# A change to a kernel

A Trainium2 kernel in raw Bass. Each change is traced through the code before it is run; then its result is given, and at the end why.

## The inputs

The reference program's inputs, by name, type and shape:

~~~text
L0_attn_inputs: float32 [8, 512, 256]
L0_attn_W_qkv: float32 [256, 4096]
L0_attn_W_out: float32 [2048, 256]
L0_ffn_alpha: float32 []
L0_ffn_w_gate: float32 [256, 8]
L0_ffn_b_gate: float32 [8]
L0_ffn_W1m: float32 [256, 1024]
L0_ffn_b1m: float32 [1024]
L0_ffn_W2m: float32 [1024, 256]
L0_ffn_b2m: float32 [256]
L0_ffn_W1e: float32 [8, 256, 1024]
L0_ffn_b1e: float32 [8, 1024]
L0_ffn_W2e: float32 [8, 1024, 256]
L0_ffn_b2e: float32 [8, 256]
L1_attn_W_write: float32 [256, 256]
L1_attn_W_read: float32 [256, 256]
L1_attn_decay: float32 [4]
L1_attn_log_alpha: float32 [4]
L1_ffn_g1: float32 [256]
L1_ffn_g2: float32 [256]
L1_ffn_wq: float32 [256, 256]
L1_ffn_wk: float32 [256, 64]
L1_ffn_wv: float32 [256, 64]
L1_ffn_wo: float32 [256, 256]
L1_ffn_gate: float32 [256, 4]
L1_ffn_w1: float32 [4, 256, 768]
L1_ffn_w2: float32 [4, 768, 256]
L1_ffn_w3: float32 [4, 256, 768]
~~~

## The kernel

This version passes the check below. Parts that the changes do not touch are left out, as marked.

~~~python
from contextlib import ExitStack
import concourse.bass as bass
import numpy as np
from concourse import mybir
F32 = mybir.dt.float32
F32R = mybir.dt.float32r
U32 = mybir.dt.uint32
ALU = mybir.AluOpType
ACT = mybir.ActivationFunctionType
AX = mybir.AxisListType
ds = bass.ds
P = 128
B, S, D = 8, 512, 256
KT = D // P
TT = S // P
# ... lines 16 to 18 left out
KVH = 16
HD = 64
def hold(ctx, nc, spent=None):
    def sb(name, shape, dt=F32):
        return ctx.enter_context(nc.sbuf_tensor(name, shape, dt))
    def ps(name, shape=(P, 512)):
        return ctx.enter_context(nc.psum_tensor(name, list(shape), F32))
    def sem(name):
        held = ctx.enter_context(nc.semaphore(name))
        if spent is not None:
# ... lines 29 to 41 left out
def layernorm_phase(nc, x_dram, ident, xh, xl, xsum, acc, w_gate, b_gate, alpha, row_sb, coef_sb, spent):
    XR = 3
    with ExitStack() as ctx:
        sb, ps, sem = hold(ctx, nc, spent)
# ... lines 46 to 108 left out
        def _(dve):
# ... lines 110 to 132 left out
            count = [0]
            def link(ins):
                count[0] += 1
                ins.then_inc(chain, 1)
                dve.wait_ge(chain, count[0])
# ... lines 138 to 165 left out
        def _(act):
# ... lines 167 to 181 left out
            for n in range(B):
# ... lines 183 to 185 left out
                for k in range(KT):
                    act.activation(xh[:, k, n * S:n * S + S], xT_ps[n % 3][k][:], ACT.Copy,
# ... lines 188 to 210 left out
def network_phase(nc, x_dram, w1_all, w2_all, b1_all, b2_all, ident, rows, coef, w1_early, w2_early, early_loaded,
                  xh_dram, xl_dram, acc, x1_dram, spent):
    R = B * NF
    with ExitStack() as ctx:
        sb, ps, sem = hold(ctx, nc)
# ... lines 216 to 321 left out
        def _(pool):
            def split_high(count, par, m):
# ... lines 324 to 351 left out
        def _(act):
# ... lines 353 to 358 left out
            for m in range(LEAD):
                raw, high, _ = pieces(0, m)[0]
                act.activation(high, raw, ACT.Copy).then_inc(w1_first, 1)
            with act.Fori(0, B // 2) as pair:
                for bp in range(2):
                    b = pair * 2 + bp
                    for f in range(NF):
                        par = (bp * NF + f) % 2
                        for m in range(MT):
# ... lines 368 to 378 left out
                            act.activation(hh[:, slot, :], hidden[:, slot, :], ACT.Copy,
# ... lines 380 to 384 left out
        def _(dve):
            def first_low(m, which, count):
                dve.wait_ge(count, m + 1)
# ... lines 388 to 394 left out
            def split_low(count, par, m):
                dve.wait_ge(w_high, count)
# ... lines 397 to 432 left out
                            dve.wait_ge(h_high, U + 1)
                            if m == 0:
                                dve.wait_ge(coef_set, r + 1)
                            if m == 2:
                                dve.wait_ge(h_low, U + SLOTS)
                                dve.tensor_copy(coef_now[:, 1 - par:2 - par], coef[:, ds((r + 1) % R, 1)])\
                                    .then_inc(coef_set, 1)
                            dve.scalar_tensor_tensor(out=hl[:, slot, :], in0=hidden[:, slot, :],
                                                     scalar=coef_now[:, par:par + 1], in1=hh[:, slot, :].bitcast(F32),
                                                     op0=ALU.mult, op1=ALU.subtract).then_inc(h_low, 1)
                            split_low(U + (LEAD + 1), par if m < MT - LEAD else 1 - par, (m + LEAD) % MT)
                            if f == 0 and m == 3:
                                mix(b, (b + (B - 1)) % B)
                            if f == 0 and m in (5, 7):
                                add(b, (m - 5) // 2)
            mix(B, B - 1)
            add(B, 0)
            add(B, 1)
        @block.tensor
        def _(pe):
            pe.sem_inc(unit_done, SLOTS)
            def hidden_sums(U, pair, c):
                c_round, m = c // MT % (2 * NF), c % MT
                par, bp = c_round % 2, c_round // NF
                if c % (NF * MT) == 0:
                    pe.wait_ge(x_loaded[bp % 2], pair * 32 + (c // (2 * NF * MT) * 32 + 32))
                pe.wait_ge(w_low, U + 1)
                w = slice(m * P, m * P + P)
                for i, (weight, x) in enumerate([(w1h, xh), (w1l, xh), (w1h, xl)]):
                    for k in range(KT):
                        ins = pe.matmul(h_ps[c % SLOTS][:], weight[par][:, k, w], x[bp][:, k, :],
                                        start=(i == 0 and k == 0), stop=(i == 2 and k == KT - 1))
                ins.then_inc(hid_ready, 1)
            def output_sums(U, c):
                c_round, m = c // MT, c % MT
                par, bp, f = c_round % 2, c_round // NF, c_round % NF
                if c < LEAD // 2:
                    pe.wait_ge(w2_rest, c + 1)
                elif c < LEAD:
                    pe.wait_ge(w2_last, c - LEAD // 2 + 1)
                pe.wait_ge(h_low, U + (SLOTS + 1))
                for k in range(KT):
                    w = slice(k * P, k * P + P)
                    for i, (weight, h) in enumerate([(w2h, hh), (w2l, hh), (w2h, hl)]):
                        ins = pe.matmul(o_ps[bp][k][:], weight[par][:, m, w], h[:, c % SLOTS, :],
                                        start=(f == 0 and m == 0 and i == 0),
                                        stop=(f == NF - 1 and m == MT - 1 and i == 2))
                ins.then_inc(unit_done, 1)
            def turn(b, half):
                if half == 0:
                    pe.wait_ge(mixed, b + 1)
                else:
                    pe.wait_ge(added, b * 2 + 1)
                for i in range(2):
                    for k in range(KT):
                        at = (2 * half + i) * P
                        ins = pe.transpose(z_ps[:, i * D + k * P:i * D + k * P + P], zT[:, k, at:at + P], ident[:])
                ins.then_inc(z_turned, 1)
            hidden_sums(0, 0, 0)
            hidden_sums(1, 0, 1)
            with pe.Fori(0, B // 2) as pair:
                for c in range(2 * NF * MT):
                    U = pair * (2 * NF * MT) + c
                    hidden_sums(pair * (2 * NF * MT) + (c + 2), pair, c + 2)
                    output_sums(U, c)
                    if c % (NF * MT) in (4, 6):
                        turn(pair * 2 + c // (NF * MT), (c % (NF * MT) - 4) // 2)
            turn(B, 0)
            turn(B, 1)
def head_attention_phase(nc, w_heads, wo_heads, slopes, ident, xh, xl, acc, xh_dram, xl_dram, row_sb, coef_sb,
                         rows_dram, coef_dram, rows, coef, w1_all, w2_all, w1_early, w2_early, early_loaded, spent):
    with ExitStack() as ctx:
        sb, ps, sem = hold(ctx, nc, spent)
        rel = sb("at_rel", [P, S])
        slope_sb = sb("at_slope", [P, 2 * KVH])
        bias = sb("at_bias", [P, 2, S])
        w_raw = [sb(f"at_w_raw{i}", [P, KT, 256]) for i in range(2)]
        wo_raw = [sb(f"at_wo_raw{i}", [P, D]) for i in range(2)]
        wh, wl = (sb(f"at_w{x}", [P, KT, 256], F32R) for x in "hl")
# ... lines 512 to 518 stand in the diff
        pT = [sb(f"at_pT{i}", [P, 2, TT, S]) for i in range(2)]
        nmax = sb("at_nmax", [P, 2 * TT])
        total = sb("at_total", [P, 2 * TT])
        recip = sb("at_recip", [P, 2 * TT])
        oh = [sb(f"at_oh{i}", [P, S], F32R) for i in range(2)]
        ol = [sb(f"at_ol{i}", [P, S], F32R) for i in range(2)]
        s_ps = [ps(f"at_s_ps{i}") for i in range(2)]
        t_ps = [ps(f"at_t_ps{i}") for i in range(2)]
        o_ps = ps("at_o_ps")
        m_ps = [ps(f"at_m_ps{i}") for i in range(3)]
        w_loaded = [sem("at_w_loaded0"), sem("at_w_loaded1")]
        slope_loaded = sem("at_slope_loaded")
        spilled = sem("at_spilled")
        gate_out = sem("at_gate_out")
        gate_back = sem("at_gate_back")
        k_copied = [sem("at_k_copied0"), sem("at_k_copied1")]
        consts = sem("at_consts")
        w_split = sem("at_w_split")
        wo_split = sem("at_wo_split")
        w_chain = sem("at_w_chain")
        scaled = sem("at_scaled")
        proj = sem("at_proj")
        scored = sem("at_scored")
        turned = sem("at_turned")
        summed = sem("at_summed")
        q_high = sem("at_q_high")
        k_high = sem("at_k_high")
        vT_out = sem("at_vT_out")
        exped = sem("at_exped")
        o_high = sem("at_o_high")
        odd_out = sem("at_odd_out")
        even_out = sem("at_even_out")
        biased = sem("at_biased")
        masked = sem("at_masked")
        recips = sem("at_recips")
        proj_out = sem("at_proj_out")
        o_low = sem("at_o_low")
        zeroed = sem("at_zeroed")
        pool_ticks, dve_ticks, pe_ticks = sem("at_pool_ticks"), sem("at_dve_ticks"), sem("at_pe_ticks")
        block = ctx.enter_context(nc.Block())
        def block_of(j):
            return (j + TT - 1) % TT
        def turned_half(half):
            return t_ps[half][:].rearrange("p (h k q) -> p h k q", h=2, q=HD)
        def turned_at(j):
            qt = block_of(j)
            return slice(qt % 2 if qt < 2 else 0, (qt % 2 if qt < 2 else 0) + qt + 1)
        def score_at(j):
            first = P if block_of(j) == 1 else 0
            return slice(first, first + (block_of(j) + 1) * P)
        def kv_count(n):
            return n * 5 + (-3)
        def q_count(n):
            return n * 5 + (-2)
        def v_count(n):
            return n * 5 + 1
        def out_count(n, m):
            return n * 5 + (15 - m)
        PAIRS = B // 2
        @block.sync
        def _(sp):
            sp.dma_start(slope_sb[:], slopes).then_inc(slope_loaded, 16)
            for i in range(2):
                sp.dma_start(w_raw[i][:], w_heads[i]).then_inc(w_loaded[i], 16)
# ... lines 583 to 591 stand in the diff
            copy_k(4, 1)
            sp.wait_ge(gate_out, 32)
            sp.dma_start(rows[:], rows_dram.rearrange("(a b) f -> a (b f)", a=1)).then_inc(gate_back, 16)
            sp.dma_start(coef[:], coef_dram.rearrange("(a b) f -> a (b f)", a=1).broadcast_to([P, B * NF]))\
                .then_inc(gate_back, 16)
            sp.wait_ge(gate_back, 32)
            row = sp.value_load(rows[0:1, 0:1], min_val=0, max_val=E0)
            sp.dma_start(w1_early[:], w1_all[ds(row, 1)].rearrange("e (k p) h -> p (e k) h", p=P)).then_inc(early_loaded, 16)
            sp.dma_start(w2_early[:], w2_all[ds(row, 1), 0:HID // 2].rearrange("e (m p) d -> p (e m) d", p=P))\
                .then_inc(early_loaded, 16)
            with sp.Fori(0, KVH // 2) as jj:
                for jp in range(2):
                    j = jj * 2 + jp
                    with sp.Fori(0, PAIRS) as pair:
                        for par in range(2):
                            copy_k(kv_count(j * B + pair * 2 + (par + 2)), par)
                    to, half = ((xh_dram, xh), (xl_dram, xl))[jp]
                    sp.dma_start(to[:, :, ds(jj * S, S)], half[:, :, ds(jj * S, S)].bitcast(F32)).then_inc(spilled, 16)
                    sp.wait_ge(w_split, j + 1)
                    sp.wait_ge(wo_split, j + 1)
                    sp.dma_start(w_raw[jp][:], w_heads[ds((j + 2) % KVH, 1)].rearrange("a p k n -> p (a k) n"))\
                        .then_inc(w_loaded[jp], 16)
                    sp.dma_start(wo_raw[jp][:], wo_heads[ds((j + 2) % KVH, 1)].rearrange("a p n -> p (a n)"))\
                        .then_inc(w_loaded[jp], 16)
            sp.wait_ge(early_loaded, 32)
# ... lines 617 to 623 stand in the diff
                      allow_small_or_imprecise_dtypes=True).then_inc(consts, 1)
            pool.wait_ge(consts, 1)
            pool.affine_select(out=rel[:], in_=rel[:], compare_op=ALU.is_ge, fill=BIG, base=S - P,
                               pattern=[[-1, S]], channel_multiplier=1).then_inc(consts, 1)
            def split(hi, lo, raw, n):
                pool.tensor_scalar(hi, raw, 1.0, 1.0, ALU.mult, ALU.mult).then_inc(w_chain, 1)
                pool.wait_ge(w_chain, n + 1)
                return pool.tensor_tensor(lo, raw, hi.bitcast(F32), ALU.subtract)
            def scale(t, j):
                wait_alone(pool, recips, t * TT + (j + 1), pool_ticks)
                for u in (2 * j, 2 * j + 1):
                    p = p_sb[:, u, 0:(block_of(j) + 1) * P]
                    pool.tensor_scalar(p, p, recip[:, u:u + 1], 1.0, ALU.mult, ALU.mult).then_inc(scaled, 1)
            def body(t):
                scale(t, 3)
                for j in range(3):
                    scale(t + 1, j)
            pool.wait_ge(w_loaded[0], 32)
            split(wh[:], wl[:], w_raw[0][:], 0).then_inc(w_split, 1)
            for j in range(3):
                scale(0, j)
            with pool.Fori(0, KVH // 2) as jj:
                for jp in range(2):
                    j = jj * 2 + jp
                    body(j * B)
                    pool.wait_ge(proj, j * (5 * B) + out_count(-1, 0))
                    wait_alone(pool, w_loaded[jp], jj * 32 + 32, pool_ticks)
                    split(woh[:], wol[:], wo_raw[jp][:], j * 2 + 1).then_inc(wo_split, 1)
                    body(j * B + 1)
                    with pool.Fori(1, PAIRS - 1) as pair:
                        for par in range(2):
                            body(j * B + pair * 2 + par)
                    pool.wait_ge(proj, j * (5 * B) + q_count(B - 1))
                    wait_alone(pool, w_loaded[1 - jp], (jj + jp) * 32 + 32, pool_ticks)
                    split(wh[:], wl[:], w_raw[1 - jp][:], j * 2 + 2).then_inc(w_split, 1)
                    body(j * B + (B - 2))
                    body(j * B + (B - 1))
        @block.scalar
        def _(act):
# ... lines 663 to 673 stand in the diff
                act.wait_ge(masked, n * 8 + (u + 3))
                act.activation(p_sb[:, u, 0:N], p_sb[:, u, 0:N], ACT.Exp, bias=nmax[:, u:u + 1],
                               scale=-1.0, accum_out=total[:, u:u + 1]).then_inc(exped, 1)
            def turn_out(n, j, par):
                qt = block_of(j)
                act.wait_ge(turned, n * TT + (3 if j == 1 else j + 1))
                act.activation(pT[par][:, :, 0:qt + 1, qt * P + HD:qt * P + P], turned_half(1)[:, :, turned_at(j), :],
                               ACT.Copy).then_inc(odd_out, 1)
            def take_o(n, par):
# ... lines 683 to 691 stand in the diff
            with act.Fori(0, KVH * B // 2) as pair:
                for par in range(2):
                    t = pair * 2 + par
# ... lines 695 to 712 stand in the diff
            dve.sem_inc(even_out, 1)
            dve.sem_inc(masked, 2)
            for tile in (woh, wol):
                dve.tensor_copy(tile[:], acc[:, 0, 0:D])
            dve.memset(v[1][:], 0.0)
            dve.memset(pT[1][:], 0.0).then_inc(zeroed, 1)
            dve.wait_ge(slope_loaded, 16)
            dve.wait_ge(consts, 2)
            def set_bias(j, first, count):
                for h in range(2):
                    at = h if first else ds((j * 2 + h) % (2 * KVH), 1)
                    slope = slope_sb[:, h:h + 1] if first else slope_sb[:, at]
                    dve.tensor_scalar(bias[:, h, :], rel[:], slope, None, ALU.mult).then_inc(biased, 1)
                dve.wait_ge(biased, count)
            def q_rest(n, par):
                dve.wait_ge(q_high, n + 1)
                dve.scalar_tensor_tensor(out=qst[par][:, 1, :], in0=m_ps[1 - par][:], scalar=-HD ** -0.5,
                                         in1=qst[par][:, 0, :].bitcast(F32), op0=ALU.mult, op1=ALU.subtract)\
# ... lines 731 to 737 stand in the diff
                dve.tensor_copy(v[par][:].rearrange("p i d -> p (i d)"), m_ps[par][:, 0:TT * HD])\
                    .then_inc(proj_out, 1)
            def mask(n, u):
                N = (block_of(u // 2) + 1) * P
                wait_alone(dve, scored, n * 8 + (6 if 2 <= u < 6 else u + 1), dve_ticks)
                dve.tensor_tensor_reduce(out=p_sb[:, u, 0:N], in0=s_ps[u % 2][:, score_at(u // 2)],
                                         in1=bias[:, u % 2, S - N:S], scale=1.0, scalar=BIG, op0=ALU.add,
                                         op1=ALU.min, accum_out=nmax[:, u:u + 1]).then_inc(masked, 1)
            def invert(n, j):
                dve.wait_ge(exped, n * 8 + (2 * j + 2))
                dve.reciprocal(recip[:, 2 * j:2 * j + 2], total[:, 2 * j:2 * j + 2]).then_inc(recips, 1)
            def turn_out(n, j, par):
                qt = block_of(j)
                dve.wait_ge(turned, n * TT + (3 if j == 1 else j + 1))
                dve.tensor_copy(pT[par][:, :, 0:qt + 1, qt * P:qt * P + HD], turned_half(0)[:, :, turned_at(j), :])\
                    .then_inc(even_out, 1)
            def add_out(n, par, b, m, skipped=0):
                dve.wait_ge(proj, out_count(n, m) + (-skipped))
                at = acc[:, m, ds(b * S, S)]
                dve.tensor_tensor(at, m_ps[2 if m else par][:], at, ALU.add).then_inc(proj_out, 1)
            def rest_o(n, par):
                dve.wait_ge(o_high, n + 1)
                dve.tensor_tensor(ol[par][:], o_ps[:], oh[par][:].bitcast(F32), ALU.subtract).then_inc(o_low, 1)
            def body(t, par, b_before, new_head=None):
                if new_head is not None:
                    dve.wait_ge(masked, t * 8 + 10)
                    set_bias(new_head, False, new_head * 2 + 2)
                turn_out(t, 0, par)
# ... lines 766 to 781 stand in the diff
                invert(t + 1, 2)
                add_out(t + (-1), 1 - par, b_before, 1)
                add_out(t + (-1), 1 - par, b_before, 0)
            set_bias(0, True, 2)
            k_rest(0, 0)
            q_rest(0, 0)
            values(3, 0)
            k_rest(1, 1)
            q_rest(1, 1)
            for u in range(2 * TT):
                mask(0, u)
            for j in range(3):
                invert(0, j)
            with dve.Fori(0, KVH) as j:
                with dve.Fori(0, PAIRS - 1) as pair:
                    for par in range(2):
                        body(j * B + pair * 2 + par, par, (pair * 2 + (par + B - 1)) % B)
                body(j * B + (B - 2), 0, B - 3)
                body(j * B + (B - 1), 1, B - 2, new_head=j + 1)
            rest_o(KVH * B, 1)
            for m in (1, 0):
                add_out(KVH * B - 1, 1, B - 1, m, skipped=3)
        @block.tensor
        def _(pe):
            def project(bank, w, b, last=None):
                terms = [(wh, xh), (wl, xh), (wh, xl)]
                for i, (weight, x) in enumerate(terms):
                    for k in range(KT):
                        if i == 2 and k == 0 and last is not None:
                            last()
                        ins = pe.matmul(bank[:], weight[:, k, w:w + P], x[:, k, ds(b * S, S)],
                                        start=(i == 0 and k == 0), stop=(i == 2 and k == KT - 1))
                ins.then_inc(proj, 1)
            def project_q(n, par, b, last):
                project(m_ps[1 - par], 0, b, last)
            def project_kv(n, par, b, last):
                project(m_ps[par], P, b, last)
            def turn_v(n, par):
                for i in range(TT):
                    ins = pe.transpose(m_ps[par][:, HD * i:HD * i + HD], vT[HD:P, P * i:P * i + P], ident[HD:P, HD:P])
                ins.then_inc(proj, 1)
            def project_out(n, par, bank_free, last):
                for m in (1, 0):
                    bank = m_ps[2 if m else par]
                    if m == 0:
                        bank_free()
                    for i, (w, o) in enumerate([(woh, oh), (wol, oh), (woh, ol)]):
                        if m == 0 and i == 2:
                            last()
                        ins = pe.matmul(bank[:], w[:, m * P:m * P + P], o[par][:], start=(i == 0), stop=(i == 2))
                    ins.then_inc(proj, 1)
            def values_free(n):
                pe.wait_ge(vT_out, n + 1)
            def turnable(n, before, upto):
                pe.wait_ge(even_out, n * TT + (before + 1))
                pe.wait_ge(odd_out, n * TT + (before + 1))
                pe.wait_ge(scaled, n * 8 + 2 * upto)
            def score(n, par, j, late=None):
                u, qt = 2 * j, block_of(j)
                at = slice(qt * P, qt * P + P)
                N = (qt + 1) * P
                if j != 2:
                    pe.wait_ge(masked, n * 8 + (u + 2))
                for i, (q, k) in enumerate([(0, 0), (1, 0), (0, 1)]):
                    if i == 2 and late is not None:
                        late()
                    for h in range(2):
                        rows = slice(HD * h, HD * h + HD)
                        ins = pe.matmul(s_ps[h][:, score_at(j)], qst[par][rows, q, at], k_twice[par][rows, k, 0:N],
                                        start=(i == 0), stop=(i == 2))
                        if i == 2:
                            ins.then_inc(scored, 1)
            def turn(j):
                qt = block_of(j)
                for h in range(2):
                    for k in range(qt + 1):
                        for half in range(2):
                            rows = slice(HD * half, HD * half + HD)
# ... lines 860 to 891 stand in the diff
                if new_out is not None:
                    pe.wait_ge(wo_split, new_out + 1)
                project_out(t + (-1), 1 - par, lambda: pe.wait_ge(proj_out, q_count(t + 2)), next_unit)
            pe.wait_ge(zeroed, 1)
            pe.wait_ge(w_split, 1)
            project(m_ps[0], P, 0)
            project(m_ps[1], 0, 0)
            values_free(0)
            pe.wait_ge(proj_out, 1)
            turn_v(0, 0)
            pe.wait_ge(proj_out, 2)
# ... lines 903 to 913 stand in the diff
            with pe.Fori(0, KVH) as j:
                body(j * B, j * PAIRS, 0, 2)
                body(j * B + 1, j * PAIRS, 1, 3, new_out=j)
                with pe.Fori(1, PAIRS - 1) as pair:
                    for par in range(2):
                        body(j * B + pair * 2 + par, j * PAIRS + pair, par, pair * 2 + (par + 2))
                body(j * B + (B - 2), j * PAIRS + (PAIRS - 1), 0, 0, new_head=j + 1)
                body(j * B + (B - 1), j * PAIRS + (PAIRS - 1), 1, 1)
            weigh(KVH * B - 1, 1)
            pe.wait_ge(o_low, KVH * B + 1)
            project_out(KVH * B - 1, 1, lambda: (pe.wait_ge(proj_out, 5 * KVH * B + 5), pe.wait_ge(vT_out, KVH * B + 2)), lambda: None)
RH = D // HD
WIDTHS = [S - P * i for i in range(TT)]
STARTS = [sum(WIDTHS[:i]) for i in range(TT)]
EPS_RMS = 1.1920928955078125e-07
def recurrence_phase(nc, x1_dram, w_write, w_read, decay, log_alpha, ident, y, r1, s_dram):
    with ExitStack() as ctx:
        sb, ps, sem = hold(ctx, nc)
        x_in = [sb(f"rc_x{i}", [P, TT, D]) for i in range(2)]
        stats = sb("rc_stats", [P, TT, 6])
        mv = sb("rc_mv", [P, TT, 2])
        std = sb("rc_std", [P, 2, TT])
        rstd = sb("rc_rstd", [P, TT])
        squares = sb("rc_squares", [P, TT, D])
        sq_sum = sb("rc_sq_sum", [P, TT])
        eps = sb("rc_eps", [P, 2])
        ww = sb("rc_ww", [P, KT, D])
        wr = sb("rc_wr", [P, KT, D])
        gam = sb("rc_gam", [P, RH])
        la = sb("rc_la", [P, RH])
        ahead = sb("rc_ahead", [P, S])
        factor = sb("rc_factor", [P, RH, S])
        yT = [sb(f"rc_yT{i}", [P, KT, S + 1]) for i in range(2)]
        v = [sb(f"rc_v{i}", [P, TT, D]) for i in range(2)]
        prod = sb("rc_prod", [P, RH, sum(WIDTHS)])
        readT = sb("rc_readT", [P, KT, S])
        s_sb = [sb(f"rc_s{i}", [P, TT, D]) for i in range(2)]
        n_ps = [ps(f"rc_n_ps{k}") for k in range(2)]
        d_ps = [[ps(f"rc_d_ps{t}{h}") for h in range(2)] for t in range(2)]
        r_ps = [ps(f"rc_r_ps{k}") for k in range(2)]
        x_loaded = [sem("rc_x_loaded0"), sem("rc_x_loaded1")]
        w_loaded = sem("rc_w_loaded")
        s_stored = [sem("rc_s_stored0"), sem("rc_s_stored1")]
        pool_chain = sem("rc_pool_chain")
        act_chain = sem("rc_act_chain")
        dve_chain = sem("rc_dve_chain")
        cleared = sem("rc_cleared")
        stats_done = sem("rc_stats_done")
        var_done = sem("rc_var_done")
        std_done = sem("rc_std_done")
        rstd_done = sem("rc_rstd_done")
        normed = sem("rc_normed")
        squared = sem("rc_squared")
        rms_done = sem("rc_rms_done")
        r1_done = sem("rc_r1_done")
        turned = sem("rc_turned")
        turn_out = sem("rc_turn_out")
        valued = sem("rc_valued")
        value_out = sem("rc_value_out")
        dotted = sem("rc_dotted")
        decayed = sem("rc_decayed")
        read = sem("rc_read")
        read_out = sem("rc_read_out")
        mixed = sem("rc_mixed")
        s_done = sem("rc_s_done")
        x_view = x1_dram.rearrange("b (i p) d -> b p i d", p=P)
        s_view = s_dram.rearrange("b (i p) d -> b p i d", p=P)
        block = ctx.enter_context(nc.Block())
        def row(vector):
            return vector.rearrange("(a h) -> a h", a=1).broadcast_to([P, RH])
        def pair_no(n, g, t):
            return (n * KT + g) * TT + t
        @block.sync
        def _(sp):
            sp.dma_start(gam[:], row(decay)).then_inc(w_loaded, 16)
            sp.dma_start(la[:], row(log_alpha)).then_inc(w_loaded, 16)
            for i in range(2):
                sp.dma_start(x_in[i][:], x_view[i]).then_inc(x_loaded[i], 16)
            sp.dma_start(ww[:], w_write.rearrange("(k p) n -> p k n", p=P)).then_inc(w_loaded, 16)
            sp.dma_start(wr[:], w_read.rearrange("(k p) n -> p k n", p=P)).then_inc(w_loaded, 16)
# ... lines 994 to 1017 left out
        def _(act):
# ... lines 1019 to 1030 left out
            def take_turn(n, k):
                act.wait_ge(turned, KT * n + k + 1)
                act.activation(yT[n % 2][:, k, 1:S + 1], n_ps[k][:], ACT.Copy).then_inc(turn_out, 1)
            def take_values(n, half):
                act.wait_ge(valued, 2 * n + half + 1)
                act.activation(v[n % 2][:, 2 * half:2 * half + 2, :].rearrange("p i d -> p (i d)"), n_ps[half][:],
                               ACT.Copy).then_inc(value_out, 1)
            def take_read(n, g):
                act.wait_ge(read, 2 * n + g + 1)
                act.activation(readT[:, g, :], r_ps[g][:], ACT.Copy).then_inc(read_out, 1)
# ... lines 1041 to 1141 left out
        def _(pe):
# ... lines 1143 to 1151 left out
            def values(n, half):
                pe.wait_ge(turn_out, KT * n + KT)
                for i in range(2):
                    for k in range(KT):
                        at = 1 + (2 * half + i) * P
                        ins = pe.matmul(n_ps[half][:, i * D:i * D + D], yT[n % 2][:, k, at:at + P], ww[:, k, :],
                                        start=(k == 0), stop=(k == KT - 1))
                ins.then_inc(valued, 1)
            def dots(n, g, t):
# ... lines 1161 to 1163 left out
                for h in range(2):
                    rows = slice(HD * h, HD * h + HD)
                    pe.matmul(d_ps[t % 2][h][:, 0:WIDTHS[t]], yT[n % 2][rows, g, P * t:P * t + P],
                              yT[n % 2][rows, g, 1 + P * t:1 + S], start=True, stop=True).then_inc(dotted, 1)
            def reads(n, g, i):
# ... lines 1169 to 1173 left out
                for h in range(2):
                    head = 2 * g + h
                    ins = pe.matmul(r_ps[g][HD * h:HD * h + HD, P * i:S], v[n % 2][:, i, HD * head:HD * head + HD],
# ... lines 1177 to 1195 left out
            for half in range(2):
                values(0, half)
            for n in range(B):
# ... lines 1199 to 1218 left out
                if more:
                    values(n + 1, 0)
                dots(n, 1, 3)
                if more:
                    values(n + 1, 1)
# ... lines 1224 to 1241 left out
    m, block, half, h, r = np.ix_(range(2), range(2), range(2), range(4), range(QD // 2))
# ... lines 1243 to 1264 left out
def attention_phase(nc, w_proj, w_out, g1, ropes, spreads, ident, y, r1, recip_dram):
    with ExitStack() as ctx:
        sb, ps, sem = hold(ctx, nc)
# ... lines 1268 to 1298 left out
        m_ps = [ps(f"aa_m_ps{i}") for i in range(2)]
# ... lines 1300 to 1351 left out
        def bank_of(n, name):
            return m_ps[PLACE[n, name] % 2]
        def made_by(n, name):
            return PLACE[n, name] + 1
        def out_by(i):
            return BY_ACT[0:i + 1].count(BY_ACT[i])
# ... lines 1358 to 1426 left out
        def _(pool):
# ... lines 1428 to 1450 left out
            def turn_q(n, m):
                count = 14 * n + 7 * m
# ... lines 1453 to 1456 left out
                pool.wait_ge(q_turned, count + 2)
                pool.tensor_tensor(turn1[:, m, :], turn1[:, m, :], turn2[:, m, :], ALU.add).then_inc(q_turned, 1)
                pool.wait_ge(q_turned, count + 3)
                pool.tensor_scalar(q_parts[low, m, 0, :], turn1[low, m, :], 1.0, 1.0, ALU.mult, ALU.mult).then_inc(q_turned, 1)
                pool.tensor_scalar(q_parts[high, m, 1, :], turn1[high, m, :], 1.0, 1.0, ALU.mult, ALU.mult).then_inc(q_turned, 1)
                pool.wait_ge(q_turned, count + 5)
                pool.tensor_tensor(q_parts[high, m, 0, :], turn1[low, m, :], q_parts[low, m, 0, :].bitcast(F32), ALU.subtract)\
                    .then_inc(q_turned, 1)
                pool.wait_ge(q_turned, count + 6)
                pool.tensor_tensor(q_parts[low, m, 1, :], turn1[high, m, :], q_parts[high, m, 1, :].bitcast(F32), ALU.subtract)\
                    .then_inc(q_turned, 1)
                pool.wait_ge(q_turned, count + 7)
# ... lines 1469 to 1476 left out
        def _(act):
            def exps(n, s, piece):
                done = (n * STEPS1 + s) * PIECES + piece
                N = S if piece < 2 else S // 2
                if s % REP == 0 and piece == 0 and group_of(n, s) >= 2:
                    act.wait_ge(weighed, group_of(n, s) - 1)
                act.wait_ge(pieced, done + 1)
                act.activation(pT[group_of(n, s) % 2][:, s % REP, piece * S:piece * S + N], b_ps[done % 3][:, 0:N], ACT.Exp, scale=-1.0)\
                    .then_inc(exped, 1)
            def take_k(n, g):
                act.wait_ge(made, made_by(n, f"k{g}"))
                for e in range(2):
                    row = slice(64 * e, 64 * e + M_ROW)
                    ins = act.activation(k_all[n % 2][row, e, g, :], bank_of(n, f"k{g}")[row, :], ACT.Copy)
                ins.then_inc(act_out, 1)
            def take_q(n, i):
                act.wait_ge(made, made_by(n, f"p{i}"))
                act.activation(q_all[n % 2][:, i, :], bank_of(n, f"p{i}")[:], ACT.Copy).then_inc(act_out, 1)
            def take_x(n, k):
                act.wait_ge(made, made_by(n, f"x{k}"))
                act.activation(xrT[:, k, :], bank_of(n, f"x{k}")[:], ACT.Copy, scale=g1_sb[:, k:k + 1]).then_inc(act_out, 1)
            def take_raw(n, m):
                act.wait_ge(made, made_by(n, f"q{m}"))
                act.activation(turn1[:, m, :], bank_of(n, f"q{m}")[:], ACT.Copy).then_inc(act_out, 1)
            def take_minus(n, g):
# ... lines 1502 to 1504 left out
                act.activation(minusT, bank_of(n, f"M{g}")[0:2 * REP, :], ACT.Copy).then_inc(act_out, 1)
            def take_o(G):
                act.wait_ge(weighed, G + 1)
                if G > 0:
                    act.wait_ge(packed, 16 * REP * G)
                    act.wait_ge(totals_in, 16 * G)
                act.activation(o_sb[:], o_ps[:], ACT.Copy).then_inc(o_out, 1)
            def take(job):
# ... lines 1513 to 1518 left out
                if job and job[1][0] == "k" and job[1] != "kk":
                    take_k(job[0], int(job[1][1]))
# ... lines 1521 to 1526 left out
            for n in range(B):
                for s in range(STEPS1):
                    G = group_of(n, s)
                    exps(n, s, 0)
                    take(late)
                    exps(n, s, 1)
                    take(side_job(n, s, 0))
                    exps(n, s, 2)
                    late = side_job(n, s, 1)
                    if s % REP == 2 and G > 0:
                        take_o(G - 1)
            take_o(GROUPS - 1)
        @block.vector
        def _(dve):
# ... lines 1541 to 1546 left out
            def take_k(n):
                dve.wait_ge(made, made_by(n, "kk"))
                bank = bank_of(n, "kk")
                dve.tensor_tensor(turn1[low, 2, :], bank[low, :], rope[low, 2, :], ALU.mult)
                dve.tensor_tensor(turn2[low, 2, :], bank[high, :], rope[high, 2, :], ALU.mult).then_inc(dve_out, 1)
            def take_v(n):
                dve.wait_ge(made, made_by(n, "v"))
                dve.tensor_copy(v[n % 2][:, :, :, 0:QD], bank_of(n, "v")[:, 0:TT * KV1 * QD]
                                .rearrange("p (i g d) -> p i g d", g=KV1, d=QD)).then_inc(dve_out, 1)
# ... lines 1556 to 1589 left out
            def take(job):
# ... lines 1591 to 1593 left out
                if name == "kk":
                    take_k(n)
                if name == "v":
                    take_v(n)
# ... lines 1598 to 1607 left out
            take_k(0)
# ... lines 1609 to 1649 left out
        def _(pe):
# ... lines 1651 to 1731 left out
            def weigh(G, k):
                n, g = divmod(G, KV1)
                if k == 0:
                    pe.wait_ge(exped, REP * PIECES * (G + 1))
                    if G > 0:
                        pe.wait_ge(o_out, G)
                for h in range(REP):
                    ins = pe.matmul(o_ps[VP * h:VP * h + VP, k * P:S], v[n % 2][:, k, g, :],
                                    pT[G % 2][:, h, BLOCK_AT[k]:BLOCK_AT[k] + S - k * P], start=(k == 0), stop=(k == TT - 1))
                if k == TT - 1:
                    ins.then_inc(weighed, 1)
# ... lines 1743 to 1781 left out
            for n in range(B):
                for s in range(STEPS1):
# ... lines 1784 to 1792 left out
                    if h == 1 and G > 0:
                        weigh(G - 1, 1)
                    if h == 2 and G > 0:
                        weigh(G - 1, 2)
                        weigh(G - 1, 3)
# ... lines 1798 to 1801 left out
                    if h == 0 and G > 0:
                        weigh(G - 1, 0)
                    if ahead:
                        score(G + 2, h, 3)
            for k in range(TT):
                weigh(GROUPS - 1, k)
# ... lines 1808 to 1842 left out
def routing_phase(nc, g2, gate, tables, ident, y, w1, w3, w2, w13_raw, w2_raw, w_loaded, owner, places, shares, xg, got,
# ... lines 1844 to 1846 left out
    with ExitStack() as ctx:
        sb, ps, sem = hold(ctx, nc)
# ... lines 1849 to 1955 left out
        def _(dve):
# ... lines 1957 to 1978 left out
            count = [1]
            def link(ins):
                count[0] += 1
                ins.then_inc(chain, 1)
                dve.wait_ge(chain, count[0])
# ... lines 1984 to 2107 left out
def expert_phase(nc, w1, w3, w2, g2, w13_raw, w2_raw, w_loaded, ident, y, owner, places, shares, xg, got, rows_dram,
                 acc_dram, x1_dram, s_dram, out_dram):
    with ExitStack() as ctx:
        sb, ps, sem = hold(ctx, nc)
# ... lines 2112 to 2202 left out
        def _(act):
            def split_high(t, m):
# ... lines 2205 to 2208 left out
                for raw, high, _ in pieces(t, m):
                    ins = act.activation(high, raw, ACT.Copy)
                ins.then_inc(w_high, 1)
            def take_x(t):
                act.wait_ge(turned, t + 1)
                for k in range(KT):
                    act.activation(xh[t % 2][:, k, :], x_ps[k][:], ACT.Copy, scale=g2_sb[:, k:k + 1]).then_inc(x_high, 1)
            def take_out(t):
# ... lines 2217 to 2219 left out
                for i in range(2):
                    act.activation(o_sb[t % 2][:, i, :], o_ps[0][:, i * D:i * D + D], ACT.Copy,
# ... lines 2222 to 2227 left out
            for t in range(TILES):
                for m in range(M1):
# ... lines 2230 to 2241 left out
                    act.activation(hh[:, m % RING1, :], hid[:, m % RING1, :], ACT.Copy).then_inc(h_high, 1)
# ... lines 2243 to 2355 left out
        sb, _, _ = hold(whole, nc)
# ... lines 2357 to 2398 left out
def lay_out(inputs):
# ... lines 2400 to 2406 left out
    w_qkv, n_q, n_kv = a["L0_attn_W_qkv"], 2 * KVH * HD, KVH * HD
    heads = [w_qkv[:, lo:hi].reshape(KT, P, KVH, -1) for lo, hi in
             ((0, n_q), (n_q, n_q + n_kv), (n_q + n_kv, n_q + 2 * n_kv))]
    slopes = (2.0 ** (-2.0 ** (-(np.log2(2 * KVH) - 3)))) ** np.arange(1, 2 * KVH + 1, dtype=np.float32)
    wq, wk, wv = a["L1_ffn_wq"], a["L1_ffn_wk"], a["L1_ffn_wv"]
    return {
        "x": a["L0_attn_inputs"],
        "w_heads": np.ascontiguousarray(join(heads, 3).transpose(2, 1, 0, 3)),
        "wo_heads": a["L0_attn_W_out"].reshape(KVH, P, D),
# ... lines 2416 to 2451 left out
~~~

## The check

Each version is built for the chip and then run in the instruction-level simulator with its race detector on. The run must end, and the outputs must be finite and agree with the reference within bounds. A version can fail by a data race, a semaphore race, a deadlock, NaN or inf, wrong values, a read of memory that it has not written, or a refusal by the build. The simulator fills memory that was never written with NaN and refuses most reads of bytes that still belong to an earlier tile. The race detector takes semaphore waits and drains, with what follows from them, as order. Queue order serves between TensorE's matmuls and transposes, except in the row-tile case below; on another engine it does not order a compute instruction's write after an earlier compute instruction's read, whatever the distance. It also counts as data races, when nothing orders them, two engines on one PSUM bank and 32-partition quadrant, reads included; two matmuls from different row tiles of one tiling mode into one bank and quadrant; and two Pool instructions in which different Q7 cores both read or both write the same 16 partitions, the cores being counted from each operand's start partition. A wait on an engine's compute instruction covers its earlier compute instructions. Most reads of SBUF or PSUM bytes last written under another tensor's name are refused, padding included.

## Change 1, to the kernel above

~~~diff
--- before.py
+++ after.py
@@ -512,7 +512,6 @@
         woh, wol = (sb(f"at_wo{x}", [P, D], F32R) for x in "hl")
         qst = [sb(f"at_q{i}", [P, 2, S], F32R) for i in range(2)]
         k_twice = [sb(f"at_k_twice{i}", [P, 2, S], F32R) for i in range(2)]
-        k_parts = sb("at_k_parts", [P, 2, S], F32R)
         vT = sb("at_vT", [P, S])
         v = [sb(f"at_v{i}", [P, TT, HD]) for i in range(2)]
         p_sb = sb("at_p", [P, 2 * TT, S])
@@ -583,9 +582,8 @@
                 sp.dma_start(wo_raw[i][:], wo_heads[i]).then_inc(w_loaded[i], 16)
             def copy_k(count, par):
                 sp.wait_ge(proj_out, count)
-                for half in range(2):
-                    sp.dma_start(k_twice[par][HD * half:HD * half + HD, :, :].bitcast(F32), k_parts[0:HD, :, :].bitcast(F32))\
-                        .then_inc(k_copied[par], 16)
+                sp.dma_start(k_twice[par][HD:P, :, :].bitcast(F32), k_twice[par][0:HD, :, :].bitcast(F32))\
+                    .then_inc(k_copied[par], 16)
             sp.dma_start(rows_dram, row_sb[:]).then_inc(gate_out, 16)
             sp.dma_start(coef_dram, coef_sb[:]).then_inc(gate_out, 16)
             copy_k(1, 0)
@@ -617,7 +615,7 @@
             sp.wait_ge(spilled, 32 * B)
             for i in range(2):
                 sp.wait_ge(w_loaded[i], 32 * (KVH // 2 + 1))
-                sp.wait_ge(k_copied[i], 32 * (KVH * B // 2 + 1))
+                sp.wait_ge(k_copied[i], 16 * (KVH * B // 2 + 1))
         @block.gpsimd
         def _(pool):
             pool.iota(rel[:], [[-1, S]], base=S - P, channel_multiplier=1,
@@ -663,11 +661,10 @@
             def take_q(count, par):
                 act.wait_ge(proj, count)
                 act.activation(qst[par][:, 0, :], m_ps[1 - par][:], ACT.Copy, scale=-HD ** -0.5).then_inc(q_high, 1)
-            def take_kv(count, par, half=None):
+            def take_k(count, par):
                 act.wait_ge(proj, count)
-                if half is not None:
-                    act.wait_ge(k_copied[1 - par], half * 32 + 32)
-                act.activation(k_parts[0:HD, 0, :], m_ps[par][0:HD, :], ACT.Copy).then_inc(k_high, 1)
+                act.activation(k_twice[par][0:HD, 0, :], m_ps[par][0:HD, :], ACT.Copy).then_inc(k_high, 1)
+            def take_v(par):
                 act.activation(vT[HD:P, :], m_ps[par][HD:P, :], ACT.Copy).then_inc(vT_out, 1)
             def exps(n, u):
                 N = (block_of(u // 2) + 1) * P
@@ -683,9 +680,11 @@
                 act.wait_ge(summed, n + 1)
                 act.activation(oh[par][:], o_ps[:], ACT.Copy).then_inc(o_high, 1)
             act.sem_inc(odd_out, 1)
-            take_kv(1, 0)
+            take_k(1, 0)
+            take_v(0)
             take_q(2, 0)
-            take_kv(4, 1, 0)
+            take_k(4, 1)
+            take_v(1)
             take_q(5, 1)
             for u in range(2 * TT):
                 exps(0, u)
@@ -695,18 +694,17 @@
                     turn_out(t, 0, par)
                     exps(t + 1, 0)
                     exps(t + 1, 1)
+                    take_o(t, 1 - par)
+                    take_k(kv_count(t + 2), par)
                     turn_out(t, 1, par)
                     turn_out(t, 2, par)
-                    take_o(t, 1 - par)
+                    take_v(par)
                     exps(t + 1, 2)
                     exps(t + 1, 3)
-                    take_kv(kv_count(t + 2), par, pair + par)
-                    exps(t + 1, 4)
-                    exps(t + 1, 5)
                     take_q(q_count(t + 2), par)
                     turn_out(t, 3, par)
-                    exps(t + 1, 6)
-                    exps(t + 1, 7)
+                    for u in range(4, 8):
+                        exps(t + 1, u)
             take_o(KVH * B, 1)
         @block.vector
         def _(dve):
@@ -731,7 +729,7 @@
                     .then_inc(proj_out, 1)
             def k_rest(n, par):
                 dve.wait_ge(k_high, n + 1)
-                dve.tensor_tensor(k_parts[0:HD, 1, :], m_ps[par][0:HD, :], k_parts[0:HD, 0, :].bitcast(F32),
+                dve.tensor_tensor(k_twice[par][0:HD, 1, :], m_ps[par][0:HD, :], k_twice[par][0:HD, 0, :].bitcast(F32),
                                   ALU.subtract).then_inc(proj_out, 1)
             def values(count, par):
                 dve.wait_ge(proj, count)
@@ -766,16 +764,17 @@
                 invert(t, 3)
                 mask(t + 1, 0)
                 mask(t + 1, 1)
+                dve.wait_ge(summed, t + 1)
+                values(v_count(t + 1), 1 - par)
+                rest_o(t, 1 - par)
+                k_rest(t + 2, par)
                 turn_out(t, 1, par)
                 turn_out(t, 2, par)
-                values(v_count(t + 1), 1 - par)
                 for u in range(2, 6):
                     mask(t + 1, u)
                 invert(t + 1, 0)
-                rest_o(t, 1 - par)
-                k_rest(t + 2, par)
+                turn_out(t, 3, par)
                 q_rest(t + 2, par)
-                turn_out(t, 3, par)
                 mask(t + 1, 6)
                 mask(t + 1, 7)
                 invert(t + 1, 1)
@@ -860,32 +859,33 @@
                             ins = pe.transpose(turned_half(half)[:, h, turned_at(j).start + k, :],
                                                p_sb[rows, 2 * j + h, k * P:k * P + P], ident[rows, rows])
                 ins.then_inc(turned, 1)
-            def weigh(n, par, last=None):
+            def weigh(n, par):
                 for k in range(TT):
-                    if k == TT - 1 and last is not None:
-                        last()
                     for h in range(2):
                         ins = pe.matmul(o_ps[HD * h:HD * h + HD, k * P:S], v[par][:, k, :],
                                         pT[par][:, h, k, k * P:S], start=(k == 0), stop=(k == TT - 1))
                 ins.then_inc(summed, 1)
             def body(t, half, par, b_next, new_head=None, new_out=None):
+                def pair_turnable():
+                    turnable(t, 1, 3)
+                    pe.wait_ge(proj_out, v_count(t + 1))
                 def next_turnable():
                     turnable(t, 3, 4)
                     pe.wait_ge(o_low, t + 1)
                 def next_unit():
                     turnable(t + 1, 0, 1)
-                    pe.wait_ge(k_copied[par], half * 32 + 64)
+                    pe.wait_ge(k_copied[par], half * 16 + 32)
                 turn(0)
                 score(t + 1, 1 - par, 0, lambda: values_free(t + 1))
                 turn_v(t + 1, 1 - par)
-                weigh(t + (-1), 1 - par, lambda: turnable(t, 1, 3))
+                weigh(t + (-1), 1 - par)
+                if new_head is not None:
+                    pe.wait_ge(w_split, new_head + 1)
+                project_kv(t + 2, par, b_next, pair_turnable)
                 turn(1)
                 turn(2)
                 score(t + 1, 1 - par, 1)
                 score(t + 1, 1 - par, 2)
-                if new_head is not None:
-                    pe.wait_ge(w_split, new_head + 1)
-                project_kv(t + 2, par, b_next, lambda: pe.wait_ge(proj_out, v_count(t + 1)))
                 project_q(t + 2, par, b_next, next_turnable)
                 turn(3)
                 score(t + 1, 1 - par, 3)
@@ -903,11 +903,11 @@
             project(m_ps[1], P, 1)
             pe.wait_ge(proj_out, 3)
             project(m_ps[0], 0, 1)
-            pe.wait_ge(k_copied[0], 32)
+            pe.wait_ge(k_copied[0], 16)
             for j in range(TT):
                 score(0, 0, j)
             pe.wait_ge(proj_out, 5)
-            pe.wait_ge(k_copied[1], 32)
+            pe.wait_ge(k_copied[1], 16)
             pe.wait_ge(even_out, 1)
             pe.wait_ge(odd_out, 1)
             pe.wait_ge(scaled, 2)
~~~

### Trace

1. The hunks, in order.
   - Allocation: `k_parts` goes, which frees 4 KiB per partition.
   - `copy_k`: one DMA now runs from `k_twice[par][0:HD]` to `[HD:P]`, adding 16 to `k_copied[par]`.
   - SP tail: 16 × 65 replaces 32 × 65.
   - ACT: `take_kv` splits into `take_k` (writes `k_twice[par][0:HD,0]`) and `take_v` (writes `vT`). The `k_copied` wait goes.
   - ACT prologue and loop are reordered: `take_o` and `take_k` move before `turn_out(t,1)`.
   - DVE `k_rest` works in `k_twice[par]`.
   - DVE body: a `summed` wait, then `values`, `rest_o` and `k_rest` move before `turn_out(t,1)`; `turn_out(t,3)` comes before `q_rest`.
   - PE: `weigh` loses `last`. `project_kv` moves directly behind `weigh` and calls `pair_turnable` at its third term. `k_copied` constants are halved.

2. Counts on `proj`. The prologue gives 1 to 5. Body t gives turn_v 5t+6, kv 5t+7, q 5t+8, out m=1 5t+9, out m=0 5t+10. `kv_count(t+2)` = 5t+7, `q_count(t+2)` = 5t+8 and `out_count(t-1,0)` = 5t+10, so all match. On `proj_out`, DVE gives values 5t+6, k_rest 5t+7, q_rest 5t+8, and adds 5t+9 and 5t+10. The reordering keeps that sequence.

3. Does `k_copied` still count right? The prologue adds one copy per parity. Unit t+2 with t = 2·half+par is copy number half+2, so 16·half+32 is right. For half 0 it is 32, for half 63 it is 1040, which is also the SP tail's 16 × 65. The next copy of a parity depends on a PE projection that follows PE's wait for the previous one, so two copies never share a pending count.

4. Can ACT overwrite `k_twice[par]` while the old DMA or `score(t)` reads it? `take_k(t+2)` waits for proj 5t+7. PE issued that after `score(t, ...)` of body t-1, and before those scores it waited for the copy of unit t. The wait on `proj` carries both. `k_rest` follows through `k_high`, and `copy_k` through `proj_out`, so the in-place K buffer is ordered.

5. `take_v` has no wait of its own, but the preceding `take_k` on ACT waited for the same projection. `vT`'s previous reader `turn_v(t+1)` is proj 5t+6, covered by 5t+7. ACT reads partitions 64-127 of `m_ps[par]` and DVE `k_rest` reads 0-63: different quadrants.

6. Is there a cycle? In body 0 PE runs turn(0), score 0, turn_v and weigh(-1), so summed reaches 1. DVE's `wait_ge(summed, 1)` passes, and `values(6, 1)` brings proj_out to 6. `pair_turnable` needs even_out 2 and odd_out 2 (both turn_out(0,0)), scaled 6 from the recips of prologue inverts 0-2, and proj_out 6. All come before anything that waits for kv. Then kv releases `take_k`, `k_rest` and turn_out 1 and 2, which let the q projection finish. turn(3) precedes DVE's `turn_out(t,3)`, and score 3 needs only mask(t+1,5). No cycle appears.

7. Next, the bank that the moved projection enters. In body t, kv(t+2) writes `m_ps[par]` from its first matmul. Who read that bank last? Body t-1 has parity 1-par. Its `project_out(t-2, par, ...)` puts m=0 in `m_ps[par]`, and DVE reads it in the last line of that body, `add_out(..., 0)`, with proj_out becoming 5t+5. For t = 1: `add_out(-1, 1, ..., 0)` of body 0 reads `m_ps[1]`, and kv(3) of body 1 writes `m_ps[1]`. Finishing that read means proj_out 10.

8. Which PE waits come between, for t = 1?
   - In body 0 after q: score(1,...,3) waits masked 16; `bank_free` waits proj_out 8; `next_unit` waits even_out 5, odd_out 5, scaled 10 and k_copied[0] 32.
   - even_out 5 is `turn_out(0,3)`, earlier in DVE body 0 than the adds. scaled 10 depends on recips 5, `invert(1,0)`, also earlier.
   - In body 1: score(2,...,0) waits masked 18. Mask(n,u) leaves 8n+u+3, so 18 is mask(1,7), still before `invert(1,1)`, `invert(1,2)` and the two adds.
   - `values_free(2)` waits vT_out 3, ACT's `take_v` in its body 0, which followed proj 7 only.
   - turn_v and weigh wait for nothing more.

9. Does `pair_turnable` close it? It asks even_out 6, which is `turn_out(1,0)`, and proj_out 11. Both are after the adds on DVE, so they would order it. But `project` calls it under `i == 2 and k == 0`, after four matmuls have written the whole bank, the first with start. Previously `turnable(t,1,3)` ran inside `weigh` at k = 3, before kv, and that even_out wait already ordered the add. The move puts it too late.

10. Could another path imply proj_out 10? The Pool `w_split` wait is absent for t = 1, and elsewhere rests on `proj` and DMA loads. The DMA copy waited proj_out 7. None reaches 10. DVE's add and the PE write touch the same bank, all four quadrants. The Trainium skill's PSUM page says such a pair of engines on one bank and quadrant must be semaphore-guarded and that the hardware does not arbitrate. Timing may usually let the add end first, since turn, score, turn_v and weigh lie between, but no wait establishes that.

11. Other places: project_q's bank `m_ps[1-par]` is read by `values(t+1)`, and proj_out 5t+6 in `pair_turnable` precedes q. `o_ps` is rewritten by weigh after o_low t+1 of the previous body. `turn(1)` follows `pair_turnable`, so its `t_ps` banks and scaled inputs are covered.

12. Weighing: copies, counts and progress hold. The unguarded pair is DVE's `add_out` m=0 read of `m_ps[1]` in body 0 against the first four kv matmuls of body 1. The missing edge is in the program on every schedule, and a detector working from waits should report it before any value goes wrong. The forecast is a data race.

Verdict before the run: it fails with a data race (chance of passing: 4 in 100).

### Result

The version failed with a data race.

~~~text
PsumBankConflict: PSUM bank conflict (core 0): PE WRITE(at_m_ps1) and the earlier DVE READ(at_m_ps1) both use PSUM bank 6, partitions 0-31, and nothing orders them: the earlier instruction is DVE instruction #170 and engine PE is only synchronized with DVE instructions through #166.
Prior Instruction I-1451 : DVE TensorTensor out=[dt.float32@acc_set:R[DVE_tmp_1454][[8192, 128], [1, 512]]] in=[dt.float32@at_m_ps1_set:[[512, 128], [1, 512]], dt.float32@acc_set:R[DVE_tmp_1454][[8192, 128], [1, 512]]] op=AluOpType.add  update:S[at_proj_out]++1
Current Instruction I-2056 :  PE Matmult out=[dt.float32@at_m_ps1_set:[[512, 128], [1, 512]]] in=[dt.float32r@xh_set+1536:[[8192, 128], [1, 512]], dt.float32r@at_wh_set+128:[[512, 128], [1, 128]]] start_tensor_calc=True stop_tensor_calc=False tile_size=(128, 128) tile_position=(0, 0) 
~~~

## Trying a fix

Step 8 found it: DVE #166 fits mask(1,7), which gives masked 18, and #170 fits the m=0 add. The PE write reads xh at 1536 = 3 * S and wh at 128 = P: unit 3's kv in body 1. Its first matmul needs proj_out 10, generally 5t+5, which is v_count(t) + 4.

~~~diff
--- before.py
+++ after.py
@@ -880,4 +880,5 @@
                 turn_v(t + 1, 1 - par)
                 weigh(t + (-1), 1 - par)
+                pe.wait_ge(proj_out, v_count(t) + 4)
                 if new_head is not None:
                     pe.wait_ge(w_split, new_head + 1)
~~~

The wait puts the last add of body t-1 before the first kv write of body t. For t = 0 it asks 5, already reached in the prologue. The add needs only PE work of body t-1, so no cycle arises, and the later increment 5t+6 follows the counted ones on DVE. The early K split, the copies and p_sb recount as ordered. The remaining risk is a second fault in left-out lines. Chance of passing: 88 in 100.

The patched version passed the check.

The run confirms that `pe.wait_ge(proj_out, v_count(t) + 4)` closes the conflict and adds no deadlock or semaphore race; the patched version was not run on a chip. It cures the fault and gives up the overlap of the first four kv matmuls with the last add. "The add needs only PE work of body t-1" is too narrow: `invert` also waits for ACT's `exped`. No printed line shows another place to mend.

## Why change 1 failed

TensorE and VectorE on one PSUM bank and 32-partition quadrant need semaphore order, which the message and the Trainium skill's PSUM page both give. In the passing kernel `weigh` called `turnable(t, 1, 3)` at k = 3. Its `even_out` wait was met by `turn_out(t, 0)`, which DVE issues after the add of body t-1. A chip would be exposed too: overlap raises `PSUM_COLLISION` with wrong reads, and a late add would read overwritten sums.

The trace in hindsight. Steps 7 to 9 decided it, and the message confirms them.

Step 8 has one false phrase: ACT's `take_v` "which followed proj 7 only". Before it ACT body 0 also waits `masked` 12 in `exps(1, 1)`, `summed` 1 in `take_o` and `turned` 3 in `turn_out`; none reaches `proj_out` 10. Step 10 leaves out that Pool's `w_split` also follows its `recips` waits. Step 1 says that the ACT prologue is reordered; there `take_kv` is only split into `take_k` and `take_v`, in the same order, and only the loop is reordered.

The other counts hold on recount: 5t+5, 5t+7, `masked` 18, `even_out` 6, 1040. The patched version's pass settles, for the simulator, the doubts about the single K copy, the in-place K buffer and a deadlock. The trace named no second fault.

To carry over. When a wait is moved behind a matmul group that now starts earlier, list every read it ordered by implication. Check that the last reader of the group's PSUM bank is waited for before the group's first matmul, not before its third term.
